# A change to a kernel

A Trainium2 kernel in raw Bass. Each change is traced through the code before it is run; then its result is given, and at the end why.

## The inputs

From the reference program:

~~~python
kernel_name = 'mk_flamingo_gated_d1_seqx_r4_4389c5'
~~~

The reference program's inputs, by name, type and shape:

~~~text
x: float32 [8, 256, 256]
ctx_1024: float32 [8, 256, 256]
mask_BxS2_bf1: bool [8, 256]
mask_BxSxS2_bf1: bool [8, 256, 256]
g_xattn: float32 [1]
g_ffn: float32 [1]
L0_xattn_Wq: float32 [256, 256]
L0_xattn_Wk: float32 [256, 256]
L0_xattn_Wv: float32 [256, 256]
L0_xattn_Wo: float32 [256, 256]
L0_xattn_bo: float32 [256]
L0_ffn_clip_x: float32 [1]
L0_ffn_clip_down: float32 [1]
L0_ffn_w_gate: float32 [704, 256]
L0_ffn_w_up: float32 [704, 256]
L0_ffn_w_down: float32 [256, 704]
~~~

## The kernel

This version passes the check below. Parts that the changes do not touch are left out, as marked.

~~~python
from contextlib import ExitStack
import concourse.bass as bass
from concourse import mybir
P = 128
ALU = mybir.AluOpType
ACT = mybir.ActivationFunctionType
AX = mybir.AxisListType
F32 = mybir.dt.float32
BF16 = mybir.dt.bfloat16
U8 = mybir.dt.uint8
I8 = mybir.dt.int8
MAGIC = 12582912.0
QMAX = 127.0
MASKED = 1e30
EPS = 1e-5
class Chain:
    def __init__(self, engine, sem):
        self.engine, self.sem, self.base, self.n = engine, sem, 0, 0
    def then(self, instruction):
        instruction.then_inc(self.sem, 1)
        self.n += 1
        return self.base + self.n
    def wait(self):
        self.engine.wait_ge(self.sem, self.base + self.n)
    def step(self, instruction):
        self.then(instruction)
        self.wait()
    def loop(self, i, per_iteration):
        self.before = self.base + self.n
        self.per = per_iteration
        self.base, self.n = self.before + i * per_iteration, 0
    def end(self, iterations):
        assert self.n == self.per, (self.n, self.per)
        self.base, self.n = self.before + iterations * self.per, 0
def flamingo_block(nc, x, ctx_in, mask_rows, mask_full, g_xattn, g_ffn, Wq, Wk, Wv, Wo, bo,
                   clip_x, clip_down, w_gate, w_up, w_down, out):
    B, S, E = x.shape
    I = w_gate.shape[0]
    H = 16
    D = E // H
    EC = E // P
    QC = S // P
    NT = B * QC
    T = B * S
    IC = -(-I // P)
    ILAST = I - (IC - 1) * P
    GROUPS = H // 4
    TERM_GROUPS = ((0, 3, 0), (3, 2, 1), (5, 1, 2))
    HI, MID, LO = (0, 2), (1, 1), (2, 0)
    KR = 6 * D
    KM = KR + 2
    HH = H // 2
    NB = S // 32
    NCH = 4
    CW = T // NCH
    CT = CW // P
    ONTO = 5
    AHEAD = 2
    PE_AT = {"max_tr": 1, ("pv", 1): H + 1, ("out", 1): 2 * H + 3, "next_max_tr": 9, ("pv", 0): 9,
             ("out", 0): H + 11}
    DVE_AT = {("row_max", 0): 3 * H + 12, ("turn", 1): H + 4, ("rec", 1): H + 5, ("back", 1): H + 9,
              ("stats", 0): 2 * H + 12, ("stats", 1): 2 * H + 12, ("turn", 0): 12,
              ("rec", 0): 13, ("means", 0): 2 * H + 13, ("back", 0): H + 3}
    ACT_AT = {"max": 1, ("scaled", 1): 2 * H + 3, "next_max": 9, ("scaled", 0): H + 11}
    PE_LAST = {"max_tr": 1, ("pv", 1): H + 1, ("out", 1): 2 * H + 2, ("out", 0): H + 7, ("out", 2): H + 8, ("pv", 0): 10}
    ACT_LAST = {"max": 1, ("scaled", 1): 2 * H + 2, ("scaled", 0): H + 7, ("scaled", 2): H + 8}
    RING, LAST = ([slot for h in range(H) for slot in (("exp", h), *(what for what, at in places.items() if at % H == h
# ... lines 68 to 70 left out
    POOL_CHUNKS, DVE_CHUNKS = (1, 4), (0, 2, 3, 5)
    SCALE = float(D) ** -0.5
    assert E == 2 * P and S == 2 * P and D == 16 and CW == 512
    scratch = nc.dram_tensor("qk_parts", (B, 10, E, S), BF16).ap()
# ... lines 75 to 77 left out
    with ExitStack() as stack:
        def sb(name, shape, dt=F32):
            return stack.enter_context(nc.sbuf_tensor(name, shape, dt))
        def pb(name, shape, dt=F32):
            return stack.enter_context(nc.psum_tensor(name, shape, dt))
        def sem(name):
            return stack.enter_context(nc.semaphore(name))
# ... lines 85 to 113 left out
        stats2 = sb("stats2", [P, QC, 6])
        mv2_now = sb("mv2_now", [P, 2, QC, 2])
        rs2 = sb("rs2", [P, NT])
        hat_t = sb("hat_t", [P, EC, CW])
# ... lines 118 to 144 left out
        def part(size, first=False):
            used[0] = size if first else used[0] + size
            assert used[0] <= 8192
            return arena[:, used[0] - size:used[0]]
# ... lines 149 to 204 left out
        pv_done, turn_done = sem("pv_done"), sem("turn_done")
# ... lines 206 to 208 left out
        out_scaled_done = sem("out_scaled_done")
        means_done, hat_done = sem("means_done"), sem("hat_done")
        row_done = sem("row_done")
        rs2_ready, amax_part, amax_spread, scale_ready = (
            sem("rs2_ready"), sem("amax_part"), sem("amax_spread"), sem("scale_ready"))
        poison_sum, x_over_scale, last_hat = sem("poison_sum"), sem("x_over_scale"), sem("last_hat")
        hat_tr, hat_t_ready, xq_first, centred = sem("hat_tr"), sem("hat_t_ready"), sem("xq_first"), sem("centred")
# ... lines 216 to 218 left out
        pad_zero, h_scale_ready = sem("pad_zero"), sem("h_scale_ready")
# ... lines 220 to 223 left out
        G, CLIP, TG, EXPC, SIG = (scal[:, n:n + 2] for n in (0, 2, 4, 6, 8))
        AMAX, S_X, INV_X, HMAX, S_H, INV_H, OUT_S, PSUM_, PALL, TMP, TMP2 = (scal[:, n:n + 1] for n in range(10, 21))
        block = stack.enter_context(nc.Block())
        def tiles(b):
            return slice(QC * b, QC * b + QC) if isinstance(b, int) else bass.ds(b * QC, QC)
        def tile(t):
            return slice(t, t + 1) if isinstance(t, int) else bass.ds(t, 1)
        def probabilities(h):
            return p_first[:, h] if h < HH else p_second[:, h - HH]
        def ring_of(b):
            return LAST if isinstance(b, int) and b == B - 1 else RING
        def ring_bank(b, what):
            return bank_a[:, ring_of(b).index(what) % 3]
# ... lines 237 to 255 left out
        def at_head(places, h, b, p, known=B, ahead=True):
            return [(what, b - at // H if at >= H else b, (p, 1 - p)[at // H % 2]) for what, at in places.items()
                    if at % H == h and at // H <= known and (ahead or "next" not in what)]
        def w_load(queue, n, w):
            queue.dma_start(w_rows[:, n], w.rearrange("(c p) e -> p c e", p=P)).then_inc(w_in[n], 16)
        def ctx_load(queue, b):
            if b >= 2:
                queue.wait_ge(ct_done, b - 1)
            queue.dma_start(ctx_rows[:, b % 2], ctx_dram[:, tiles(b)]).then_inc(c_in[b % 2], 16)
        def product_free(n, c):
            if c in POOL_CHUNKS:
                return pool_h_done, 2 * n + (c // 3 + 1)
            return h_done, 4 * n + (DVE_CHUNKS.index(c) + 1)
        def up_free(n, c):
            if c in POOL_CHUNKS:
                return up_copied, 2 * n + (c // 3 + 1)
            return product_free(n, c)
        def hats(n):
            return v_all[:, n * CT:(n + 1) * CT].rearrange("p t e -> p (t e)")
        def alone(engine):
            engine.sem_inc(carrier, 1)
        def pairs(engine, first, last, step):
            with engine.Fori(0, (last - first + 1) // 2) as i:
                step(i * 2 + first, first % 2, i)
                step(i * 2 + (first + 1), 1 - first % 2, i)
        @block.sync
        def _(sp):
            def x_load(b):
                if b >= 2:
                    sp.wait_ge(x_in[b % 2], 16 * (b // 2))
                sp.dma_start(x_rows[:, tiles(b)], x_dram[:, tiles(b)]).then_inc(x_in[b % 2], 16)
# ... lines 287 to 306 left out
                sp.dma_start(scal[:, n:n + 1], v.partition_broadcast(P)).then_inc(small_in, 16)
            sp.dma_start(tg_bo[:], bo.partition_broadcast(P)).then_inc(small_in, 16)
            sp.dma_start(pad_u8[:], mask_rows.rearrange("b (c p) -> (b c) p", p=P)).then_inc(pad_in, 16)
            def stack_load(b, p, quarter):
                h = slice(4 * quarter, 4 * quarter + 4)
                for at, n, k in TERM_GROUPS:
                    pair = scratch[tile(b), 0:2 * (3 + k)].rearrange("a (w k) (d h) s -> (a k d) w h s", w=2, h=H)
                    sp.dma_start(qk_st[at * D:(at + n) * D, :, p, h], pair[0:n * D, :, h]
                                 ).then_inc(stack_in[p][quarter], 16)
            def max_rows(b, p, half):
                sp.wait_ge(mp_done, 2 * b + half + 1)
                for k in range(2):
                    sp.dma_start(q_st[KR + k:KR + k + 1, p, HH * half:HH * half + HH],
                                 max_parts[:, half, k]).then_inc(max_in[half], 16)
            for b in range(B):
                if b == 7:
                    max_rows(0, 0, 0)
                if b + 4 < B:
                    ctx_load(sp, b + 4)
                sp.wait_ge(mid_done, 2 * b + 2)
                sp.wait_ge(lo_done, 2 * b + 2)
                sp.dma_start(scratch[b, 0:6].rearrange("k (c p) s -> p (k c) s", p=P),
                             parts[:, b % 2].rearrange("p w k (c s) -> p (w k c) s", c=EC)
                             ).then_inc(parts_out[b % 2], 16)
                if b == 0:
                    x_load(7)
                if b == 1:
                    w_load(sp, 3, Wo)
                if 2 <= b <= 5:
                    first, half = divmod(b - 2, 2)
                    sp.wait_ge(parts_out[first], 32)
                    stack_load(first, first, 2 * half)
                    stack_load(first, first, 2 * half + 1)
            def step(b, p, i=None, ahead=True, after=True):
                max_rows(b, p, 1)
                if isinstance(b, int) and b < 2:
                    sp.wait_ge(parts_out[p], 16 + 16 * B // 2)
                for quarter in range(4):
                    if quarter == 2 and ahead:
                        max_rows(b + 1, 1 - p, 0)
                    if after:
                        sp.wait_ge(s_done, H * b + 4 * quarter + 4)
                        stack_load(b + 2, p, quarter)
            step(0, 0)
            step(1, 1)
            pairs(sp, 2, 5, step)
            step(6, 0, after=False)
            step(7, 1, ahead=False, after=False)
            sp.wait_ge(scale_ready, 1)
            for b in range(ONTO):
                sp.wait_ge(x2_done, QC * (b + 1))
                sp.dma_start(out_dram[:, tiles(b)], x_rows[:, tiles(b)]).then_inc(x2_stored, 16)
            for b in range(ONTO, B - 1):
                sp.wait_ge(row_sum, b - ONTO + 1)
                sp.dma_start(out_dram[:, tiles(b)], x_rows[:, tiles(b)]).then_inc(stored, 16)
            sp.wait_ge(out_last, 1)
            sp.dma_start(out_dram[:, T // P - 2], x_rows[:, T // P - 2]).then_inc(stored, 16)
            sp.wait_ge(stored, 16 * (B - ONTO))
            sp.wait_ge(stored_act, 16)
            sp.wait_ge(summed, 16 * ONTO)
        @block.gpsimd
        def _(pool):
            chain = Chain(pool, pool_chain)
            pool.memset(ident_f[:], 0.0).then_inc(idents, 1)
            pool.memset(ident_b[:], 0.0).then_inc(idents, 1)
            pool.wait_ge(idents, 2)
            for m in (ident_f, ident_b):
                pool.affine_select(out=m[:], in_=m[:], compare_op=ALU.not_equal, fill=1.0, base=0,
                                   pattern=[[-1, P]], channel_multiplier=1).then_inc(idents, 1)
            chain.step(pool.memset(minus_half[:], -0.5))
            pool.sem_inc(rs2_ready, 1)
            pool.sem_inc(hat_done, 1)
            pool.memset(wd_t[ILAST:P, IC - 1], 0.0).then_inc(pad_zero, 1)
            pool.wait_ge(pad_zero, 1)
            pool.memset(k_st[KR:KM].rearrange("r a h s -> r (a h s)").bitcast(mybir.dt.uint32), 0x3F803F80
                        ).then_inc(ones_rows, 1)
            pool.wait_ge(ones_rows, 1)
            def rstd(y, var, v, t, out):
                alone(pool)
                chain.step(pool.tensor_scalar(v, var, EPS, None, ALU.add))
                chain.step(pool.tensor_tensor(y, v, minus_half[:], ALU.pow))
                chain.step(pool.tensor_tensor(t, v, y, ALU.mult))
                chain.step(pool.tensor_tensor(v, t, y, ALU.mult))
                alone(pool)
                chain.step(pool.tensor_scalar(t, v, -0.5, 1.5, ALU.mult, ALU.add))
                alone(pool)
                return pool.tensor_tensor(out, y, t, ALU.mult)
            def rough_root(var):
                alone(pool)
                chain.step(pool.tensor_scalar(rough[:, 0], var, EPS, None, ALU.add))
                pool.tensor_tensor(rough[:, 1], rough[:, 0], minus_half[:], ALU.pow).then_inc(rough_done, 1)
            def project_rstd(b, p, i=None):
                pool.wait_ge(stats_done, b + 1)
                rstd(rs1[:, p], mv1[:, p, :, 1], newton[:, 0], newton[:, 1], rs1[:, p]).then_inc(rstd_done, 1)
            def lo_parts(b, p):
                for w in range(2):
                    pool.wait_ge(mid_done, 2 * b + w + 1)
                    pool.tensor_tensor(parts[:, p, w, LO[w]], resid[:, p, w], parts[:, p, w, MID[w]],
                                       ALU.subtract).then_inc(lo_done, 1)
            def project(b, p, i=None):
                project_rstd(b + 3, 1 - p)
                lo_parts(b, p)
            for b in range(3):
                project_rstd(b, b % 2)
            pool.wait_ge(rstd_done, 3)
            with pool.Fori(0, 2) as i:
                chain.loop(i, 10)
                project(i * 2, 0)
                project(i * 2 + 1, 1)
            chain.end(2)
            pool.wait_ge(w_in[3], 16)
            pool.wait_ge(w_tr, 1)
            for f in range(EC):
                for k in range(EC):
                    cols = slice(k * P, (k + 1) * P)
                    done = pool.tensor_copy(w_rows[:, 0, f, cols].rearrange("p (n g d) -> p n g d", n=4, g=2),
                                            w_rows[:, 3, f, cols].rearrange("p (g n d) -> p n g d", g=2, n=4))
            done.then_inc(wo_ordered, 1)
            def v_copy(b, p):
                alone(pool)
                pool.tensor_copy(v_cur[:, p, :, :, 0:D],
                                 v_all[:, tiles(b)].rearrange("p c (h d) -> p c h d", h=H)).then_inc(v_ready, 1)
            def max_split(b, half):
                pool.wait_ge(mf_done, 2 * b + half + 1)
                alone(pool)
                chain.step(pool.tensor_copy(max_parts[:, half, 0], max_f[:, half]))
                pool.tensor_tensor(max_parts[:, half, 1], max_f[:, half], max_parts[:, half, 0],
                                   ALU.subtract).then_inc(mp_done, 1)
            def second_rstd(b, p):
                pool.wait_ge(means_done, b + 1)
                alone(pool)
                rstd(newton[:, 2], mv2_now[:, p, :, 1], newton[:, 0], newton[:, 1], rs2[:, tiles(b)]).then_inc(rs2_ready, 1)
            def hat(b, p):
                pool.wait_ge(v_ready, b + 1)
                chain.step(pool.tensor_scalar(minus_mean[:, p], mv2_now[:, p, :, 0], -1.0, 0.0, ALU.mult, ALU.add))
                pool.wait_ge(rs2_ready, b + 2)
                for c in range(QC):
                    t = tile(b * QC + c)
                    done = pool.tensor_scalar(v_all[:, t].squeeze(1), x_rows[:, t].squeeze(1), minus_mean[:, p, c:c + 1],
                                              rs2[:, t], ALU.add, ALU.mult)
                done.then_inc(hat_done, 1)
            def residual(b, c):
                pool.wait_ge(x_res_ready, b + 1)
                pool.wait_ge(out_scaled_done, QC * b + c + 1)
                t = tile(b * QC + c)
                pool.tensor_tensor(x_rows[:, t].squeeze(1), x_rows[:, t].squeeze(1), out_scaled[:, c], ALU.add
                                   ).then_inc(x2_done, 1)
            def scale_heads(b, pair):
                pool.wait_ge(rec_done, 2 * b + pair + 1)
                if 2 * b + pair:
                    pool.wait_ge(at_done, 2 * b + pair)
                pool.tensor_tensor(att[:].rearrange("p j g d -> p g j d"), turned[:, :, :, 0:D],
                                   rec[:].unsqueeze(3).to_broadcast([P, 2, NB, D]), ALU.mult).then_inc(scaled_done, 1)
            def add_bias(b):
                pool.tensor_tensor(x_rows[:, tiles(b)], x_rows[:, tiles(b)],
                                   tg_bo[:].unsqueeze(1).to_broadcast([P, QC, E]), ALU.add
                                   ).then_inc(x_res_ready, 1)
            def step(b, p):
                if b:
                    pool.wait_ge(max_in[1], 32 * b)
                max_split(b, 1)
                if b >= 3:
                    hat(b - 3, 1 - p)
                if b:
                    scale_heads(b - 1, 1)
                    pool.wait_ge(pv_done, GROUPS * b)
                v_copy(b + 1, 1 - p)
                if b >= 2:
                    residual(b - 2, 1)
                add_bias(b)
                pool.wait_ge(max_in[0], 32 * (b + 1))
                max_split(b + 1, 0)
                if b:
                    residual(b - 1, 0)
                scale_heads(b, 0)
                if 2 <= b < B - 2:
                    second_rstd(b - 2, p)
            project(4, 0)
            lo_parts(5, 1)
            pool.wait_ge(v_stored, 2)
            pool.wait_ge(consts, 1)
            v_copy(0, 0)
            lo_parts(6, 0)
            max_split(0, 0)
            lo_parts(7, 1)
            pool.wait_ge(tg_ready, 1)
            pool.wait_ge(v_stored, B + 1)
            for b in range(B - 1):
                step(b, b % 2)
            pool.wait_ge(max_in[1], 32 * (B - 1))
            max_split(B - 1, 1)
            add_bias(B - 1)
            residual(B - 3, 1)
            second_rstd(B - 4, 0)
            residual(B - 2, 0)
            residual(B - 2, 1)
            hat(B - 4, 0)
            second_rstd(B - 3, 1)
            hat(B - 3, 1)
            second_rstd(B - 2, 0)
            pool.wait_ge(means_done, B)
            rough_root(mv2_now[:, 1, :, 1])
            pool.wait_ge(rs2_ready, B + 1)
            pool.wait_ge(pv_done, GROUPS * B)
            pool.memset(h_all[ILAST:P, IC - 1], 0.0).then_inc(pad_zero, 1)
            pool.wait_ge(pad_zero, 2)
            def over_scale(n):
                pool.tensor_scalar(x_int[:, n].rearrange("p t e -> p (t e)"), hats(n), INV_X, 0.0, ALU.mult, ALU.add
                                   ).then_inc(pool_x, 1)
            def quantise(n):
                over_scale(n)
                pool.wait_ge(pool_x, n)
                pool.tensor_copy(xq_b[:, n], x_int[:, n]).then_inc(xq_ready, 1)
            pool.wait_ge(scale_ready, 2)
            quantise(1)
            for n in range(NCH):
                for m, c in enumerate(POOL_CHUNKS):
                    pool.wait_ge(silu_done, n * IC + c + 4)
                    pool.wait_ge(up_copied, 2 * n + m + 2)
                    pool.tensor_tensor(h_all[:, c, n * CW:(n + 1) * CW], up_scaled[:], silu[:, 1], ALU.mult
                                       ).then_inc(pool_h_done, 1)
                    if n < 2 and m == 0:
                        if n:
                            pool.wait_ge(last_hat, 1)
                        over_scale(n + 2)
                    elif n < 2:
                        pool.wait_ge(pool_x, n + 2)
                        pool.tensor_copy(xq_b[:, n + 2], x_int[:, n + 2]).then_inc(xq_ready, 1)
            pool.wait_ge(x2_stored, 16 * ONTO)
            for b in range(ONTO):
                pool.wait_ge(y_scaled, b + 5)
                pool.dma_start(out_dram[:, tiles(b)], v_all[:, tiles(b)], accum_op=ALU.add).then_inc(summed, 16)
            for b in range(ONTO, B - 1):
                pool.wait_ge(y_scaled, b + 5)
                pool.tensor_tensor(x_rows[:, tiles(b)], x_rows[:, tiles(b)], v_all[:, tiles(b)], ALU.add
                                   ).then_inc(row_sum, 1)
        @block.scalar
        def _(act):
            ctx_load(act, 0)
            w_load(act, 1, Wk)
            w_load(act, 2, Wv)
            act.dma_start(mask_u8[:], mask_full.rearrange("b (c p) s -> p (b c) s", p=P)).then_inc(mask_in, 16)
            act.sem_inc(silu_done, 3)
            def weight_copy(n):
                act.wait_ge(w_tr, n + 1)
                src = spare[n % 2][:].rearrange("p (c f) -> p c f", c=EC)
                if n < 2:
                    for c in range(EC):
                        done = act.activation(w_t[:, n, c].rearrange("p (d h) -> p d h", d=D),
                                              src[:, c].rearrange("p (h d) -> p d h", d=D), ACT.Copy)
                else:
                    done = act.activation(w_t[:, n], src, ACT.Copy)
                done.then_inc(w_ready, 1)
            def xt_copy(b, p):
                act.wait_ge(xt_done, b + 1)
                act.activation(xn_t[:, p], bank_b[:, p], ACT.Copy).then_inc(xn_t_ready, 1)
            def project(b, p, j, ahead=True, pieces=(0, 0, 0), middle=None, first=None):
                for w, done in enumerate((q_done, k_done)):
                    act.wait_ge(done, b + 1)
                    if w == 0:
                        act.wait_ge(parts_out[p], 16 * j + 16)
                    act.activation(parts[:, p, w, HI[w]], bank_a[:, w], ACT.Copy).then_inc(hi_done, 1)
                    if w == 0:
                        if middle:
                            middle()
                        round_weights(pieces[0], pieces[1])
                if first:
                    first()
                for w in range(2):
                    act.wait_ge(res_done, 2 * b + w + 3)
                    act.activation(parts[:, p, w, MID[w]], resid[:, p, w], ACT.Copy).then_inc(mid_done, 1)
                    if w == 0:
                        act.wait_ge(v_done, b + 1)
                        act.activation(v_all[:, tiles(b)], bank_o[:].rearrange("p (c e) -> p c e", c=QC), ACT.Copy
                                       ).then_inc(v_stored, 1)
                if ahead:
                    xt_copy(b + 2, p)
                round_weights(pieces[1], pieces[2])
            for n in range(2):
                weight_copy(n)
            xt_copy(0, 0)
            act.wait_ge(consts, 3)
            def second_batch():
                weight_copy(2)
                xt_copy(1, 1)
            def max_copy(b, half, start=False):
                act.wait_ge(mt_done, 2 * b + half + 1)
                if not start:
                    act.wait_ge(mp_done, 2 * b + half - 1)
                src = bank_m if start and not half else ring_bank(b - 1 + half, "max_tr" if half else "next_max_tr")
                act.activation(max_f[:, half], src[0:HH, 0:S], ACT.Copy).then_inc(mf_done, 1)
            weight_pieces = [(wgu_rows[0:r, g, c], wgu_int[0:r, g, c], g * IC + c, r) for g in range(2) for c in range(IC)
                             for r in [P if c < IC - 1 else ILAST]]
            weight_pieces += [(wd_rows[:, c], wd_int[:, c], 2 * IC + c, P) for c in range(EC)]
            def round_weights(first, last):
                if last > first:
                    act.wait_ge(w_scaled, 1)
                for rows, whole, n, r in weight_pieces[first:last]:
                    act.activation(whole, rows, ACT.Copy, scale=w_inv[0:r, n:n + 1]).then_inc(w_rounded, 1)
            def widen_weights(whole, to, rounded):
                act.wait_ge(w_rounded, rounded)
                act.activation(to, whole, ACT.Copy).then_inc(w_whole, 1)
            def gate_up_rows(g, first, last, rounded):
                widen_weights(wgu_int[:, g, first:last], wgu_b[:, g, first:last], rounded)
            def weights_beside(b, h):
                if h == 1 and b < 6:
                    round_weights(b + 8, b + 9)
                if h == 1 and b in (2, 3):
                    gate_up_rows(b - 2, 4, 5, (5, 11)[b - 2])
                if h == 9 and b in (0, 1):
                    gate_up_rows(0, 2 * b, 2 * b + 2, 2 * b + 2)
                if h == 9 and b in (2, 3):
                    gate_up_rows(1, 2 * b - 4, 2 * b - 2, (8, 10)[b - 2])
                if h == 9 and b == 4:
                    widen_weights(wgu_int[0:ILAST, :, IC - 1], wgu_b[0:ILAST, :, IC - 1], 12)
                if h == 9 and b in (5, 6):
                    widen_weights(wd_int[:, b - 5], wd_b[:, b - 5], b + 8)
            def mask_biases(b):
                act.wait_ge(mask_in, 16)
                t = bass.ds(b * (2 * QC), 2 * QC)
                act.activation(mask_bias[:, t], mask_u8[:, t], ACT.Identity, scale=MASKED, bias=minus_masked[:]
                               ).then_inc(mask_ready, 1)
            for b in range(4):
                project(b, b % 2, b // 2, first=second_batch if b == 0 else None)
                mask_biases(b)
            act.wait_ge(small_in, 80)
            act.activation(TG, G, ACT.Tanh).then_inc(tanhs, 1)
            act.activation(EXPC, CLIP, ACT.Exp, scale=-1.0).then_inc(tanhs, 1)
            project(4, 0, 2)
            act.wait_ge(ffn_w_in, 80)
            project(5, 1, 2, pieces=(0, 1, 2))
            weight_copy(3)
            project(6, 0, 3, ahead=False, pieces=(2, 3, 5))
            project(7, 1, 3, ahead=False, pieces=(5, 6, 8), middle=lambda: max_copy(0, 0, True))
            def exp(b, h):
                act.wait_ge(s_done, H * b + h + 1)
                if b:
                    act.wait_ge(pv_done, GROUPS * (b - 1) + h // 4 + 1)
                act.activation(probabilities(h), ring_bank(b, ("exp", h)).rearrange("p (c s) -> p c s", c=QC), ACT.Exp,
                               scale=SCALE).then_inc(exp_done, 1)
            def scaled_out(b, c, bank):
                act.wait_ge(wo_done, QC * b + c + 1)
                if b:
                    act.wait_ge(x2_done, QC * (b - 1) + c + 1)
                t = b * QC + c
                act.activation(out_scaled[:, c], bank[:, 0:E], ACT.Copy, scale=gate_x[:, t:t + 1]
                               ).then_inc(out_scaled_done, 1)
            def ffn_weights(n):
                act.wait_ge(wq_tr, n + 1)
                bank = bank_b[:, n % 2].bitcast(BF16)
                if n < 9:
                    c = 2 * (n - 6)
                    w = 2 if n < 8 else 1
                    act.activation(wd_t[:, c:c + w], bank[:, 0:w * E].rearrange("p (c e) -> p c e", c=w),
                                   ACT.Copy).then_inc(wq_ready, 1)
                else:
                    act.activation(wd_t[0:ILAST, IC - 1], bank[0:ILAST, 0:E], ACT.Copy).then_inc(wq_ready, 1)
            def other(what, b, of, start=False):
                if what == "max":
                    max_copy(b, 1, start)
                elif what == "next_max":
                    max_copy(b + 1, 0)
                else:
                    scaled_out(of, min(what[1], 1), ring_bank(b, ("out", what[1])))
            def step(b, p, ahead=True):
                if b == 0:
                    act.wait_ge(parts_out[0], 16 + 16 * B // 2)
                for h in range(H):
                    exp(b, h)
                    for what, of, _ in at_head(ACT_AT if ahead else ACT_LAST, h, b, p, b, ahead):
                        other(what, b, of, b == 0)
                    weights_beside(b, h)
            for b in range(7):
                step(b, b % 2)
            step(7, 1, ahead=False)
            act.wait_ge(gate_ready, 1)
            for n in range(6, 10):
                ffn_weights(n)
            act.wait_ge(diag_done, 1)
            act.activation(wd_scale[:], bank_o[:, 0:E], ACT.Copy).then_inc(wd_scale_ready, 1)
            for f in range(EC):
                act.wait_ge(hat_tr, f + 1)
                act.activation(hat_t[:, f], bank_a[:, f], ACT.Copy).then_inc(hat_t_ready, 1)
            act.activation(scal[:, 21:22], magic[:], ACT.Silu)
            for b in (B - 2, B - 1):
                act.wait_ge(rs2_ready, b + 2)
                act.wait_ge(row_done, b + 1)
                for t in range(b * QC, b * QC + QC):
                    done = act.activation(v_all[:, t], v_all[:, t], ACT.Copy, scale=rs2[:, t:t + 1])
            done.then_inc(last_hat, 1)
            act.wait_ge(scale_ready, 1)
            def xq_copy(n):
                act.wait_ge(xq_tr, n)
                act.activation(xq_t[:, :, bass.ds(n * CW, CW)],
                               bank_m[:].bitcast(BF16).rearrange("p (k t) -> p k t", k=EC), ACT.Copy
                               ).then_inc(xq_t_ready, 1)
            def silus(n, copy=True):
                for c in range(IC):
                    u = n * IC + c
                    r = P if c < IC - 1 else ILAST
                    act.wait_ge(gate_done, u + 1)
                    act.wait_ge(*product_free(n, c))
                    act.activation(silu[0:r, c % 3], bank_b[0:r, c % 3], ACT.Silu,
                                   scale=w_scale_x[0:r, c:c + 1]).then_inc(silu_done, 1)
                    if c in POOL_CHUNKS:
                        act.wait_ge(up_done, u + 1)
                        act.activation(up_scaled[:], bank_a[:, 0], ACT.Copy, scale=w_scale_x[:, IC + c:IC + c + 1]
# ... lines 714 to 733 left out
        def _(dve):
# ... lines 735 to 741 left out
            def stats(b, p, j):
                dve.wait_ge(x_in[p], j * 16 + 16)
                alone(dve)
                for c in range(QC):
                    chain.then(dve.bn_stats(stats1[:, p, c], x_rows[:, tile(b * QC + c)]))
                chain.wait()
                alone(dve)
                for c in range(QC):
                    done = dve.bn_aggr(mv1[:, p, c], stats1[:, p, c])
                done.then_inc(stats_done, 1)
            def root(n, out, done):
                dve.wait_ge(rough_done, n)
                chain.step(dve.scalar_tensor_tensor(rough[:, 2], rough[:, 1], -0.5, rough[:, 0], ALU.mult, ALU.mult))
                chain.step(dve.scalar_tensor_tensor(rough[:, 3], rough[:, 2], 1.0, rough[:, 1], ALU.mult, ALU.mult))
                dve.scalar_tensor_tensor(out, rough[:, 3], 1.5, rough[:, 1], ALU.add, ALU.mult).then_inc(done, 1)
            def normalise(b, p):
                dve.wait_ge(rstd_done, b + 1)
                for c in range(QC):
                    done = dve.tensor_scalar(xn[:, p, c], x_rows[:, tile(b * QC + c)].squeeze(1),
                                             mv1[:, p, c, 0:1], rs1[:, p, c:c + 1], ALU.subtract, ALU.mult)
                done.then_inc(xn_ready, 1)
            def ctx_copy(b, p):
                dve.wait_ge(ct_done, b + 1)
                dve.tensor_copy(ctx_t[:, p], bank_b[:, 2 + p]).then_inc(ctx_t_ready, 1)
            def maxima(b, p, h, bank):
                dve.wait_ge(a_done, H * b + h + 1)
                dve.tensor_reduce(neg_max[:, p, :, h], bank.rearrange("p (c s) -> p c s", c=QC),
                                  axis=AX.X, op=ALU.max, negate=True).then_inc(max_done, 1)
            def residue(b, p, w):
                dve.wait_ge(hi_done, 2 * b + w + 1)
                dve.tensor_tensor(resid[:, p, w], bank_a[:, w], parts[:, p, w, HI[w]], ALU.subtract
                                  ).then_inc(res_done, 1)
            def project(b, p, j, xs=True, st=True):
                if xs:
                    normalise(b + 2, p)
                if st:
                    stats(b + 3, 1 - p, j + 1 + p)
                for w in range(2):
                    residue(b, p, w)
                if xs:
                    ctx_copy(b + 2, p)
            def mask_sums(n):
                dve.wait_ge(mask_in, 16)
                t = bass.ds(n * (NT // 4), NT // 4)
                chain.then(dve.tensor_reduce(mask_sum[:, t], mask_u8[:, t], axis=AX.X, op=ALU.add))
            def weight_amax(g):
                dve.wait_ge(ffn_w_in, 80)
                chain.then(dve.tensor_reduce(w_amax[:, bass.ds(g * IC, IC - 1)], wgu_rows[:, tile(g), 0:IC - 1].squeeze(1),
                                             axis=AX.X, op=ALU.max, apply_absolute_value=True))
                chain.then(dve.tensor_reduce(w_amax[0:ILAST, bass.ds(g * IC + (IC - 1), 1)],
                                             wgu_rows[0:ILAST, tile(g), IC - 1].squeeze(1),
                                             axis=AX.X, op=ALU.max, apply_absolute_value=True))
# ... lines 794 to 833 left out
            def project_and_maxima(b, p, first):
                for w in range(2):
                    maxima(0, 0, first + 2 * w, bank_b[:, 2 * w])
                    maxima(0, 0, first + 2 * w + 1, bank_b[:, 2 * w + 1])
                    dve.wait_ge(hi_done, 2 * b + w + 1)
                    dve.tensor_tensor(resid[:, p, w], bank_a[:, w], parts[:, p, w, HI[w]], ALU.subtract
                                      ).then_inc(res_done, 1)
                for h in range(first + 4, first + HH):
                    maxima(0, 0, h, bank_b[:, h % 4])
            project_and_maxima(6, 0, 0)
            project_and_maxima(7, 1, HH)
            def turn(b, pair, g=slice(0, 2)):
                dve.wait_ge(pv_done, GROUPS * b + 2 * pair + g.stop)
                if 2 * b + pair:
                    dve.wait_ge(scaled_done, min(2 * b + pair, 2 * B - 3))
                done = dve.transpose(turned[:, g].rearrange("p g j r -> p (g j r)"), bank_o[:, g.start * S:g.stop * S])
                done.then_inc(turn_done, 1)
            def reciprocals(b, pair, g=slice(0, 2), turns=1, own=False):
                dve.wait_ge(turn_done, 2 * b + pair + turns)
                if not own:
                    dve.reciprocal(rec[:, g], turned[:, g, :, D]).then_inc(rec_done, 1)
                else:
                    chain.then(dve.reciprocal(rec[:, g], turned[:, g, :, D]))
            def scale_heads(g=slice(0, 2)):
                chain.wait()
                chain.then(dve.tensor_tensor(att[:, :, g].rearrange("p j g d -> p g j d"), turned[:, g, :, 0:D],
                                             rec[:, g].unsqueeze(3).to_broadcast([P, g.stop - g.start, NB, D]),
                                             ALU.mult))
            def back(b, p, pair, own=False):
                if own:
                    chain.wait()
                else:
                    dve.wait_ge(scaled_done, 2 * b + pair + 1)
                if pair == 0 and not (isinstance(b, int) and b < 2):
                    dve.wait_ge(wo_done, QC * (b - 1))
                dve.transpose(att_t[:, p, pair], att[:].rearrange("p j g d -> p (j g d)")).then_inc(at_done, 1)
            def residual(b):
                dve.wait_ge(x_res_ready, b + 1)
                for c in range(QC):
                    t = b * QC + c
                    dve.wait_ge(wo_done, QC * b + c + 1)
                    dve.scalar_tensor_tensor(x_rows[:, t], bank_b[:, 2 + c, 0:E], gate_x[:, t:t + 1],
                                             x_rows[:, t], ALU.mult, ALU.add).then_inc(x2_done, 1)
            def row_stats(b, c):
                dve.wait_ge(x2_done, QC * (b + 1))
                alone(dve)
                chain.then(dve.bn_stats(stats2[:, c], x_rows[:, tile(b * QC + c)]))
            def row_means(b, p):
                chain.wait()
                if not (isinstance(b, int) and b == 0):
                    dve.wait_ge(hat_done, b)
                alone(dve)
                for c in range(QC):
                    done = dve.bn_aggr(mv2_now[:, p, c], stats2[:, c])
                done.then_inc(means_done, 1)
            def row_maxima(b):
                dve.wait_ge(hat_done, b + 2)
                dve.tensor_reduce(row_max[:, tiles(b)], v_all[:, tiles(b)], axis=AX.X, op=ALU.max,
                                  apply_absolute_value=True).then_inc(row_done, 1)
            def centred_maxima(b):
                dve.wait_ge(means_done, b + 1)
                dve.wait_ge(v_ready, b + 1)
                for c in range(QC):
                    done = dve.tensor_scalar(v_all[:, b * QC + c], x_rows[:, b * QC + c],
                                             mv2_now[:, b % 2, c, 0:1], None, ALU.subtract)
                done.then_inc(centred, 1)
                dve.wait_ge(centred, b - (B - 3))
                dve.tensor_reduce(row_max[:, tiles(b)], v_all[:, tiles(b)], axis=AX.X, op=ALU.max,
                                  apply_absolute_value=True).then_inc(row_done, 1)
            def gate_up_weights(n):
                dve.wait_ge(wq_tr, n + 1)
                g, c = n // 3, 2 * (n % 3)
                w = min(2 * P, I - c * P)
                dve.tensor_copy(wgu_t[:, g, :, c * P:c * P + w],
                                bank_b[:, n % 2].bitcast(BF16)[:, 0:2 * EC * P].rearrange("p (k f) -> p k f", k=EC)[:, :, 0:w]
                                ).then_inc(wq_ready_dve, 1)
            def down_scales():
                for c in range(EC):
                    done = dve.tensor_scalar(wd_diag[:, c], ident_f[:], w_scale[:, 2 * IC + c:2 * IC + c + 1],
                                             None, ALU.mult)
                done.then_inc(diag_ready, 1)
# ... lines 915 to 927 left out
            def step(b, p, known=B):
                for h in range(H):
                    for what, of, q in at_head(DVE_AT, h, b, p, known):
                        other(what, of, q)
                    maxima(b + 1, 1 - p, h, bank_b[:, h % 4])
            def groups(b, pair, g=slice(0, 2), turns=1):
                turn(b, pair, g)
                reciprocals(b, pair, g, turns, own=True)
                scale_heads(g)
            def statistics(b):
                row_stats(b, 0)
                row_stats(b, 1)
                row_means(b, b % 2)
# ... lines 941 to 967 left out
            last = slice((B - 1) * QC, B * QC)
            root(1, rs2[:, last], rs2_ready)
            dve.wait_ge(rs2_ready, B + 1)
            dve.wait_ge(row_done, B)
            both = slice((B - 2) * QC, B * QC)
# ... lines 973 to 989 left out
            def h_maximum(n, c):
                r, u = (P if c < IC - 1 else ILAST), n * IC + c
                if c in POOL_CHUNKS:
                    dve.wait_ge(pool_h_done, 2 * n + c // 3 + 2)
                else:
                    dve.wait_ge(h_done, 4 * n + DVE_CHUNKS.index(c) + 3)
                chain.then(dve.tensor_reduce(h_max[0:r, tile(u)], h_all[0:r, c, bass.ds(n * CW, CW)], axis=AX.X, op=ALU.max,
                                             apply_absolute_value=True))
            def products(n):
                for c, maxima_of in zip(DVE_CHUNKS, ((), (0,), (2, 1), (3,))):
                    r, u = (P if c < IC - 1 else ILAST), n * IC + c
                    dve.wait_ge(up_done, u + 1)
                    dve.wait_ge(silu_done, u + 4)
                    dve.scalar_tensor_tensor(h_all[0:r, c, bass.ds(n * CW, CW)], up_banks[c % 3][0:r],
                                             w_scale_x[0:r, IC + c:IC + c + 1], silu[0:r, c % 3],
                                             ALU.mult, ALU.mult).then_inc(h_done, 1)
                    for m in maxima_of:
                        h_maximum(n, m)
                h_maximum(n, IC - 1)
                h_maximum(n, 4)
# ... lines 1010 to 1021 left out
            def whole(b):
                dve.wait_ge(h_int_ready, b + 1)
                t = slice(b * S + (P if b == 0 else 0), (b + 1) * S)
                dve.tensor_copy(hq[:, :, t], h_int[:, b, :, P if b == 0 else 0:S]).then_inc(hq_ready, 1)
            def scale_down(b):
                if b == 0:
                    chain.wait()
                dve.wait_ge(down_done, b + 1)
                dve.tensor_tensor(v_all[:, tiles(b)], bank_b[:, b % 4].rearrange("p (c e) -> p c e", c=QC),
                                  wd_scale[:].unsqueeze(1).to_broadcast([P, QC, E]), ALU.mult
                                  ).then_inc(y_scaled, 1)
# ... lines 1033 to 1049 left out
            def weight_tr(n):
                if n < 3:
                    pe.wait_ge(w_in[n], 16)
                else:
                    pe.wait_ge(wo_ordered, 1)
                rows = w_rows[:, n % 3]
                for k in range(EC):
                    for f in range(EC):
                        done = tr(spare[n % 2][:, k * E + f * P:k * E + (f + 1) * P],
                                  rows[:, f, k * P:(k + 1) * P], ident_f[:])
                done.then_inc(w_tr, 1)
# ... lines 1061 to 1073 left out
            def max_tr(b, p, half, to, used):
                if used:
                    pe.wait_ge(*used)
                pe.wait_ge(max_done, H * b + HH * (half + 1))
                for c in range(QC):
                    done = tr(to[0:HH, c * P:(c + 1) * P], neg_max[:, p, c, HH * half:HH * (half + 1)], ident_f[:])
                done.then_inc(mt_done, 1)
# ... lines 1081 to 1121 left out
            def unread(n):
                for _ in range(n):
                    mm(bank_b[:, 3, 0:P], ident_b[:], ident_b[:], start=True, stop=True)
# ... lines 1125 to 1129 left out
            def second_batch():
                weight_tr(2)
                x_tr(1, 1, 0)
                pe.wait_ge(w_ready, 3)
# ... lines 1134 to 1142 left out
            def project_and_scores(b, p, j, first, masked):
                def scores(n):
                    early_scores(first + n, masked)
                    if first and n == 1:
                        max_tr(0, 0, 0, bank_m, (w_ready, 4))
                project(b, p, j, ahead=False, between=scores)
                for n in range(6, HH):
                    scores(n)
# ... lines 1151 to 1176 left out
                def scores_for_max(b, p, j, h):
                    if h % 4 == 0:
                        pe.wait_ge(stack_in[p][h // 4], 48 * j + 48)
                    pe.wait_ge(max_done, H * b + h - 3)
                    for c in range(QC):
                        to = bank_b[:, h % 4, c * S:(c + 1) * S]
                        done = mm(to, q_st[0:KR, p, h, c * P:(c + 1) * P], k_st[0:KR, p, h], start=True,
                                  stop=not masked)
                        if masked:
                            done = mm(to, ident_b[:], mask_bias[:, tile(b * QC + c)].squeeze(1), start=False, stop=True)
                    done.then_inc(a_done, 1)
# ... lines 1188 to 1202 left out
                def product_with_v(b, p, g, start=False):
                    if g == 0:
                        pe.wait_ge(v_ready, b + 1)
                    pe.wait_ge(exp_done, H * b + 4 * g + 4)
                    if g % 2 == 0 and not start:
                        pe.wait_ge(turn_done, 2 * b + g // 2)
                    for k in range(QC):
                        for n in range(4):
                            h = 4 * g + n
                            done = mm(bank_o[n * 2 * D:(n + 1) * 2 * D, g % 2 * S:(g % 2 + 1) * S], v_cur[:, p, k, h],
                                      probabilities(h)[:, k], start=(k == 0), stop=(k == QC - 1))
                    done.then_inc(pv_done, 1)
                def project_out(b, p, c, to, used):
                    if used:
                        pe.wait_ge(*used)
                    pe.wait_ge(at_done, 2 * b + 2)
                    for f in range(EC):
                        done = mm(to[:, 0:E], att_t[:, p, f, c * P:(c + 1) * P], w_t[:, 3, f],
                                  start=(f == 0), stop=(f == EC - 1))
                    done.then_inc(wo_done, 1)
                def other(what, b, p, of, q, known):
                    if what == "max_tr":
                        max_tr(b, p, 1, ring_bank(b, what), ring_free(b, what, known))
                    elif what == "next_max_tr":
                        max_tr(b + 1, 1 - p, 0, ring_bank(b, what), ring_free(b, what, known))
                    elif what[0] == "out":
                        project_out(of, q, min(what[1], 1), ring_bank(b, what), ring_free(b, what, known))
                    else:
                        for g in range(2 * what[1], 2 * what[1] + 2):
                            product_with_v(of, q, g, known == 0 and g == 0)
# ... lines 1233 to 1282 left out
            def spread(to, column):
                return tr(to, column.to_broadcast([P, P]), ident_f[:])
            def weight_scales():
                pe.wait_ge(turn_done, 2 * B + 1)
                pe.wait_ge(diag_ready, 1)
                pe.wait_ge(poison_sum, 1)
                mm(bank_o[:, 0:E], ones_f[:], wd_diag[:].rearrange("p c e -> p (c e)"), start=True, stop=True)
                spread(bank_o[:, E:E + P], PSUM_).then_inc(diag_done, 1)
# ... lines 1291 to 1300 left out
                def xq_transpose(n):
                    pe.wait_ge(xq_ready, n)
                    bank = bank_m[:].bitcast(BF16)
                    for k in range(EC):
                        for t in range(CT):
                            done = tr(bank[:, k * CW + t * P:k * CW + (t + 1) * P], xq_b[:, n, t, k * P:(k + 1) * P],
                                      ident_b[:])
                    done.then_inc(xq_tr, 1)
# ... lines 1309 to 1344 left out
                def down_tile(b, c, to):
                    pe.wait_ge(hq_ready, b + 2 if b else c + 1)
                    for f in range(IC):
                        last = mm(to, hq[:, f, bass.ds(b * S + c * P, P)], wd_t[:, f],
                                  start=(f == 0), stop=(f == IC - 1))
                    return last
                def down(b, bank):
                    pe.wait_ge(y_scaled, b + 1)
                    for c in range(QC):
                        last = down_tile(b, c, bank_b[:, bank, c * E:(c + 1) * E])
                    last.then_inc(down_done, 1)
# ... lines 1356 to 1368 left out
_INS = ['x', 'ctx_1024', 'mask_BxS2_bf1', 'mask_BxSxS2_bf1', 'g_xattn', 'g_ffn', 'L0_xattn_Wq', 'L0_xattn_Wk',
        'L0_xattn_Wv', 'L0_xattn_Wo', 'L0_xattn_bo', 'L0_ffn_clip_x', 'L0_ffn_clip_down', 'L0_ffn_w_gate',
        'L0_ffn_w_up', 'L0_ffn_w_down']
def kernel(**inputs):
# ... lines 1373 to 1378 left out
    for name in _INS:
# ... lines 1380 to 1383 left out
        args.append(nc.dram_tensor(f"in_{name}", a.shape, _mybir.dt.from_np(a.dtype), kind="ExternalInput").ap())
    shape = inputs['x'].shape
    out = nc.dram_tensor("out_0", shape, _mybir.dt.float32, kind="ExternalOutput").ap()
# ... lines 1387 to 1390 left out
~~~

## The check

Each version is built for the chip and then run in the instruction-level simulator with its race detector on. The run must end, and the outputs must be finite and agree with the reference within bounds. A version can fail by a data race, a semaphore race, a deadlock, NaN or inf, wrong values, a read of memory that it has not written, or a refusal by the build. The simulator fills memory that was never written with NaN and refuses most reads of bytes that still belong to an earlier tile. The race detector takes semaphore waits and drains, with what follows from them, as order. Queue order serves between TensorE's matmuls and transposes, except in the row-tile case below; on another engine it does not order a compute instruction's write after an earlier compute instruction's read, whatever the distance. It also counts as data races, when nothing orders them, two engines on one PSUM bank and 32-partition quadrant, reads included; two matmuls from different row tiles of one tiling mode into one bank and quadrant; and two Pool instructions in which different Q7 cores both read or both write the same 16 partitions, the cores being counted from each operand's start partition. A wait on an engine's compute instruction covers its earlier compute instructions. Most reads of SBUF or PSUM bytes last written under another tensor's name are refused, padding included.

## Change 1, to the kernel above

~~~diff
--- before.py
+++ after.py
@@ -504,12 +504,11 @@
             second_rstd(B - 3, 1)
             hat(B - 3, 1)
             second_rstd(B - 2, 0)
-            pool.wait_ge(means_done, B)
-            rough_root(mv2_now[:, 1, :, 1])
-            pool.wait_ge(rs2_ready, B + 1)
             pool.wait_ge(pv_done, GROUPS * B)
             pool.memset(h_all[ILAST:P, IC - 1], 0.0).then_inc(pad_zero, 1)
             pool.wait_ge(pad_zero, 2)
+            pool.wait_ge(means_done, B)
+            rough_root(mv2_now[:, 1, :, 1])
             def over_scale(n):
                 pool.tensor_scalar(x_int[:, n].rearrange("p t e -> p (t e)"), hats(n), INV_X, 0.0, ALU.mult, ALU.add
                                    ).then_inc(pool_x, 1)
~~~

### Trace

1. The single hunk is on the Pool queue.
- `pool.wait_ge(means_done, B)` and `rough_root(mv2_now[:, 1, :, 1])` move from before to after the block `wait_ge(pv_done, GROUPS * B)`, `memset(h_all[ILAST:P, IC - 1])`, `wait_ge(pad_zero, 2)`.
- `pool.wait_ge(rs2_ready, B + 1)` is removed.
- Touched: `means_done`, `rs2_ready`, `rough_done`, `pv_done`, `pad_zero`, `pool_chain`, `carrier`, and the buffers `rough`, `minus_half`, `mv2_now`, `h_all`. No shapes, operands or space change.

2. Numbers. `step(7, 1, ahead=False)` gives B = 8. GROUPS = 4, so the pv wait is for 32 and the means wait is for 8.

3. Increments of `rs2_ready`. Pool adds 1 at the start by `sem_inc`. `second_rstd(b)` adds 1 for b = 0..3 in `step` (`2 <= b < B - 2`, argument b - 2), giving 2..5. After the loop, b = 4, 5, 6 give 6, 7, 8. DVE's `root(1, rs2[:, last], rs2_ready)` adds the ninth. The removed wait for 9 therefore covered both Pool's last `rstd` multiply and DVE's root.

4. Can two increments of `rs2_ready` now swap? ACT waits `rs2_ready >= b + 2` for b = 6, that is 8, then reads `rs2[:, 12:14]`. If DVE's increment could land before Pool's eighth, the value 8 would have two possible sources.
- DVE's root waits `rough_done >= 1`, raised by the last instruction of `rough_root`.
- Pool's eighth increment is on the unchained final `tensor_tensor(out, y, t, ALU.mult)` of `second_rstd(6)`.
- `rough_root` begins with `chain.step(pool.tensor_scalar(rough[:, 0], ...))`, a wait on a later Pool instruction, which by the check's rule covers the earlier ones.
- After the change, `wait_ge(pad_zero, 2)` on the memset also sits between them.
The eighth increment precedes `rough_done`, which precedes the ninth. This suspicion closes.

5. Deadlock: `rough_root` now waits behind `pv_done >= 32`. Does the last `product_with_v` depend on `rough_done`?
- Its printed waits are `v_ready`, `exp_done` and `turn_done`. The `v_ready` increments come from `v_copy` in Pool's earlier steps.
- `means_done >= 8` needs `row_means(7)`, which follows `row_stats(7, c)` with `wait_ge(x2_done, QC * (b + 1))` = 16.
- Pool's residuals cover batches up to 6, giving 14. The last two increments come from DVE's `residual(7)`, which waits `wo_done` 15 and 16.
- The last output matmuls of batch 7 wait `at_done >= 16`. That comes from `back`, after `turn(7, 1)` with `wait_ge(pv_done, GROUPS * b + 2 * pair + g.stop)` = 28 + 2 + 2 = 32.
So `pv_done` is already 32 whenever `means_done` reaches 8, and the pv wait adds no condition to `rough_root`. No new cycle forms there. The DVE tail calls (941 to 967) are left out.

6. Does moving the memset ahead of `means_done >= 8` block anything? It waits only for `pv_done` and its own `pad_zero`. The first increment came from the `wd_t` memset, so 2 is reached by this memset alone. Pool cannot stall here.

7. The memset loses the guards `means_done >= 8` and `rs2_ready >= 9`. Does it now overwrite bytes still in use? The allocation of `h_all` (118 to 144) is left out. The printed `part()` carves slices from `arena`, so aliasing is possible.
- The surviving guard `pv_done >= 32` marks the last PE read of `probabilities(h)` and `v_cur`. PE completes matmuls in program order, as the Trainium skill's page "TensorE: Matmul & The Clock Gate" states, so all score matmuls issued earlier are covered too.
- Through `exp_done >= 128` it also covers every ACT exp.
- Not covered any more, among others: DVE's last `turn`, `reciprocals`, `scale_heads`, `back` (`turned`, `rec`, `att`, `att_t`), PE's last output matmuls reading `att_t` and `w_t[:, 3]`, ACT's `scaled_out`, and root on `rough`.
No printed line places `h_all` on any of these. The pv wait was implied by the old `means_done` wait, which marks it as the guard written for this memset. The remaining exposure cannot be settled from printed lines.

8. Pool neighbours. Before the memset stands the multiply writing `rs2` and reading `newton`, starting at partition 0. The memset writes `h_all` from partition ILAST. The rule on Q7 cores concerns different cores writing the same 16 partitions.
- A start at ILAST shifts the core count against a start at 0, so the pair multiply/memset, both writing, falls under this rule, and it is now without its former wait on `rs2_ready`.
- Before the change, `rs2_ready >= 9` separated them. The same pattern at the start is fenced: `chain.step(memset(minus_half))` precedes the `wd_t[ILAST:P]` memset, and `wait_ge(pad_zero, 1)` follows it.
- Does `pv_done >= 32` imply the multiply finished? That multiply follows `means_done >= 7` and five chained steps. No printed wait of `product_with_v`, `exp` or `turn` for batch 7 names `rs2_ready`. `turn` caps `scaled_done` at 13, raised before this point. Nothing orders them.
- Counted from each start partition, partitions ILAST onward belong to core 0 in the memset and core ILAST/16 in the multiply. ILAST is above 0, so the cores differ for any ILAST of 16 or more.

9. After the memset, `pad_zero >= 2` fences `rough_root`. `rough_root`'s final `pow` is followed by `wait_ge(scale_ready, 2)` and full-partition operations, which raises no core mismatch.

10. Forecast. No deadlock or semaphore race was found. The removed `rs2_ready` wait leaves the `rs2` write and the offset `h_all` memset unordered, both writing partitions from ILAST up on different Q7 cores. This is expected to be reported as a data race.

Verdict before the run: it fails with a data race (chance of passing: 14 in 100).

### Result

The version failed with a data race.

~~~text
RaceCondition: Serialization hazard (Pool instruction with Q7 core 4 writing SBUF partitions 64-79 then Pool instruction with Q7 core 0 writing SBUF partitions 64-79): the earlier instruction is Pool instruction #215 and engine Pool is only synchronized with Pool instructions through #214 when the current instruction issues; two Q7 cores both reading, or both writing, the same 16 SBUF partitions at the same time can corrupt data and hang the Pool engine (seen on trn2 hardware). Make the Pool engine wait for the earlier instruction's completion before it issues the current one.
Earlier instruction:
I-895 :  PL TensorTensor out=[dt.float32@rs2_set+12:[[16, 128], [1, 2]]] in=[dt.float32@newton_set+4:[[6, 128], [1, 2]], dt.float32@newton_set+2:[[6, 128], [1, 2]]] op=AluOpType.mult  update:S[rs2_ready]++1
Current instruction:
I-897 :  PL Memset wait:S[pv_done]>=32 out=[dt.float32@big_set+796672:[[12288, 64], [1, 2048]]] mode=Const constant=0  update:S[pad_zero]++1
~~~

## Trying a fix

Step 8 found this: instruction #215 is the multiply of `second_rstd(6)` writing `rs2`, not known complete when the `h_all` memset from partition 64 issues, so cores 4 and 0 can meet on partitions 64-79. Its own increment, the eighth of `rs2_ready`, is the completion to await.

~~~diff
--- before.py
+++ after.py
@@ -506,4 +506,5 @@
             second_rstd(B - 2, 0)
             pool.wait_ge(pv_done, GROUPS * B)
+            pool.wait_ge(rs2_ready, B)
             pool.memset(h_all[ILAST:P, IC - 1], 0.0).then_inc(pad_zero, 1)
             pool.wait_ge(pad_zero, 2)
~~~

Before the memset, `rs2_ready` can hold only Pool's eight increments, because the ninth needs `rough_done`, raised later. The wait for 8 therefore covers #215 and cannot deadlock. The memset still precedes `rough_root`, and the removed wait for 9 stays out. The remaining risk is that `h_all` shares bytes, in left-out lines, with a buffer that only `means_done` or the wait for 9 had guarded. The wait on `pv_done` likely covers that sharing. Chance of passing: 86 in 100.

The patched version passed the check.

The run bears out that awaiting `rs2_ready` at 8 removes the reported hazard; the patched version was not run on a chip. The patch cures the fault with a real completion wait and keeps the whole reordering. It gives up only the overlap of the memset with the multiply before it. The pass shows no other reported race on the bytes of `h_all`, but not that `pv_done` covers a sharing there, which the forecast guessed from left-out lines.

## Why change 1 failed

The check's rule on different Q7 cores writing the same 16 partitions decides the case. The Trainium skill's "GPSIMD Engine Reference" confirms that consecutive Pool instructions are no barrier between cores, and the message says that such an overlap can corrupt data and hang Pool on trn2. Before the change, the `chain.step` in `rough_root` and then `pool.wait_ge(rs2_ready, B + 1)` protected these lines.

The trace in hindsight. Step 8 decided it, but credited only `rs2_ready >= 9` as the former guard; the moved `chain.step` in `rough_root` also separated the pair. Its words that partitions `ILAST` onward belong to core 0 in the memset and to core `ILAST`/16 in the multiply hold only for the first 16 of them: over partitions 64 to 127 the memset uses cores 0 to 3 and the multiply cores 4 to 7, so the cores still differ. Step 7 is wrong on two entries of its list of work no longer covered. ACT's `scaled_out` ends with batch 6, and Pool's `residual(B - 2, 1)` had already waited for `out_scaled_done >= 14` before the memset. DVE's `root` waits for `rough_done`, which now comes after the memset's `pad_zero` wait, so it is ordered too.

Steps 5 and 7 rested on left-out lines: the DVE tail calls and the allocation of `h_all`. The patched version keeps the memset ahead of `means_done >= 8` and passes, so step 7's aliasing doubt raises no reported race, and step 5's finding of no deadlock holds in the simulator.

To carry over. When Pool instructions are reordered or a Pool wait is removed, check every pair that no wait separates any more, adjacent or not, and compare writes with writes and reads with reads. Where different Q7 cores, counted from each operand's start partition, both write or both read the same 16 partitions, a wait that covers the earlier instruction's completion or an explicit drain must stand between the two, even when the tensors differ.
